# A change to a kernel

A Trainium2 kernel in Tile for eight cores. Each change is traced through the code before it is run; then its result is given, and at the end why.

## The inputs

From the reference program:

~~~python
kernel_name = 'mk_cond_seq_d1_seqx_r2_5cddd0'
~~~

The reference program's inputs, by name, type and shape, before any split over the cores:

~~~text
x: bfloat16 [64, 128, 512]
cond_1024: bfloat16 [64, 512]
L0_cond_norm1_w: bfloat16 [512]
L0_cond_film1_w: bfloat16 [512, 1024]
L0_cond_film1_b: bfloat16 [1024]
L0_cond_q_w: bfloat16 [512, 512]
L0_cond_q_b: bfloat16 [512]
L0_cond_k_w: bfloat16 [512, 512]
L0_cond_k_b: bfloat16 [512]
L0_cond_v_w: bfloat16 [512, 512]
L0_cond_v_b: bfloat16 [512]
L0_cond_proj_w: bfloat16 [512, 512]
L0_cond_proj_b: bfloat16 [512]
L0_cond_norm2_w: bfloat16 [512]
L0_cond_film2_w: bfloat16 [512, 1024]
L0_cond_film2_b: bfloat16 [1024]
L0_cond_mlp_w1: bfloat16 [512, 2048]
L0_cond_mlp_b1: bfloat16 [2048]
L0_cond_mlp_w2: bfloat16 [2048, 512]
L0_cond_mlp_b2: bfloat16 [512]
~~~

## The kernel

This version passes the check below.

~~~python
from concourse import bass, mybir
from concourse.libnrt import (
    PhysicalAddress,
    get_dma_mask_from_physical,
    logical_to_physical_core_id,
)
from concourse.masks import make_identity
P = 128
D = 512
H = 2048
NB = 8
RANKS = [list(range(8))]
BF = mybir.dt.bfloat16
F32 = mybir.dt.float32
ALU = mybir.AluOpType
ACTF = mybir.ActivationFunctionType
AX = mybir.AxisListType
ENG = mybir.EngineType
ALL = ("core_a", "core_b", "hbm")
L = "L0_cond_"
EPS = 1e-6
SCALE = D ** -0.5
def input_shard_spec():
    return {
        "x": (ALL, None, None),
        L + "film1_w": (None, ALL),
        L + "film2_w": (None, ALL),
        L + "k_w": (ALL, None),
        L + "proj_w": (None, ALL),
    }
def route_to_rank0(arm):
    lg = arm.logical
    root = logical_to_physical_core_id(lg - lg % 8, arm.node_id_4 & 1, trn_type="TRN2")
    pa = PhysicalAddress.from_phys(root)
    mask = 0 if lg % 8 == 0 else get_dma_mask_from_physical(arm.pa.phys, root)
    return lg % 8, pa, mask
def kernel(tc, ins, outs):
    nc = tc.nc
    out = outs[0]
    w = {k[len(L):]: v for k, v in ins.items() if k.startswith(L)}
    x_in, cond_in = ins["x"], ins["cond_1024"]
    def after(ins_, dep):
        tc.add_manual_dep(
            ins_.ins, dep.ins.name,
            mybir.DependencyInfo(mybir.DependencyClass.Sync, mybir.DependencyReason.DATA),
            reason="order of loads")
    with (
        tc.tile_pool(name="const", bufs=1) as cp,
        tc.tile_pool(name="work", bufs=2) as wp,
        tc.tile_pool(name="mm", bufs=4, space=bass.MemoryType.PSUM) as pm,
        tc.tile_pool(name="tp", bufs=2, space=bass.MemoryType.PSUM) as pt,
        tc.tile_pool(name="sc", bufs=2, space=bass.MemoryType.PSUM) as psc,
        tc.manual_schedule(),
    ):
        wk = cp.tile([64, D], BF, name="wk")
        wq = cp.tile([P, 4, D], BF, name="wq", tag="ta")
        cond = cp.tile([64, D], BF, name="cond")
        fw = cp.tile([P, 2, 4, P], BF, name="fw")
        xa = [cp.tile([P, 4, D], BF, name="x%d" % h) for h in range(2)]
        wv = cp.tile([P, 4, D], BF, name="wv", tag="tb")
        wpj = cp.tile([P, 4, 64], BF, name="wpj")
        qv = w["q_w"][:, :].rearrange("(t p) d -> p t d", p=P)
        xv = x_in[:, :, :].rearrange("b p d -> p b d")
        nc.sync.dma_start(out=wk[:], in_=w["k_w"][:, :])
        nc.scalar.dma_start(out=wq[:, 0:2], in_=qv[:, 0:2])
        nc.sync.dma_start(out=wq[:, 2:4], in_=qv[:, 2:4])
        nc.scalar.dma_start(out=cond[:], in_=cond_in[:, :])
        nc.sync.dma_start(out=fw[:, 0], in_=w["film1_w"][:, :].rearrange("(t p) f -> p t f", p=P))
        nc.sync.dma_start(out=xa[0][:, 0:2], in_=xv[:, 0:2])
        nc.sync.dma_start(out=xa[0][:, 2:4], in_=xv[:, 2:4])
        nc.sync.dma_start(out=wpj[:], in_=w["proj_w"][:, :].rearrange("(t p) d -> p t d", p=P))
        nc.sync.dma_start(out=wv[:], in_=w["v_w"][:, :].rearrange("(t p) d -> p t d", p=P))
        def rows_tile(names, nm):
            n = sum(w[k].shape[0] // P for k in names)
            t = cp.tile([n, P], BF, name=nm)
            r = 0
            for k in names:
                m = w[k].shape[0] // P
                nc.gpsimd.dma_start(out=t[r:r + m, :], in_=w[k][:].rearrange("(k p) -> k p", p=P))
                at[k] = r
                r += m
            return t, n
        at = {}
        ident = cp.tile([P, P], BF, name="ident")
        make_identity(nc, ident[:])
        veca, na = rows_tile(("q_b", "v_b", "film1_b", "norm1_w"), "veca")
        mhalf = cp.tile([P, 8], F32, name="mhalf")
        nc.vector.memset(mhalf[:], -0.5)
        fr = [cp.tile([P, 8, 8], F32, name="fr%d" % k) for k in range(2)]
        prod = [cp.tile([P, 5, 8, 64], BF, name="prod%d" % k) for k in range(2)]
        def turned(src, nm):
            tps = pt.tile([P, 4, 64], BF, name="tps")
            for t in range(4):
                nc.tensor.transpose(tps[:, t], src[:, t * P:(t + 1) * P], ident[:64, :64])
            c = cp.tile([P, 4, 64], BF, name=nm)
            nc.vector.tensor_copy(c[:], tps[:])
            return c
        def film_shard(k):
            ps = psc.tile([P, 64], F32, name="fps", tag="sps")
            for t in range(4):
                nc.tensor.matmul(ps[:], fw[:, k, t], condT[:, t], start=t == 0, stop=t == 3)
            fl = cp.tile([P, 64], F32, name="fl%d" % k)
            nc.vector.tensor_copy(fl[:], ps[:])
            return fl
        def columns(src, n, nm, dt):
            ps = pt.tile([P, 64], BF, name="tps")
            nc.tensor.transpose(ps[:, :n], src[:], ident[:n, :n])
            c = cp.tile([P, n], dt, name=nm)
            nc.vector.tensor_copy(c[:], ps[:, :n])
            return c
        def turn_block(src, lt, it, eng, pool, tag):
            tps = pool.tile([P, 4, P], BF, name="tw", tag=tag)
            for dt in range(4):
                nc.tensor.transpose(tps[:, dt], src[:, it, dt * P:(dt + 1) * P], ident[:])
            o = lt[:, :, it * P:(it + 1) * P]
            if eng:
                nc.scalar.copy(o, tps[:])
            else:
                nc.vector.tensor_copy(o, tps[:])
        def weight_product(lt, rhs, bias):
            ps = psc.tile([P, 5, 64], F32, name="wps", tag="sps")
            for it in range(4):
                for dt in range(4):
                    nc.tensor.matmul(ps[:, it], lt[:, dt, it * P:(it + 1) * P], rhs[:, dt], start=dt == 0, stop=dt == 3)
            for dt in range(4):
                nc.tensor.matmul(ps[:, 4], bias[:, dt:dt + 1].to_broadcast([P, P]), rhs[:, dt], start=dt == 0, stop=dt == 3)
            return ps
        scl, shf = [None, None], [None, None]
        def film_cols(k, c):
            fb, nw = at["film%d_b" % (k + 1)], at["norm%d_w" % (k + 1)]
            f = cp.tile([P, 8, 8], F32, name="film%d" % k)
            nc.vector.tensor_tensor(f[:], fr[k][:], c[:, fb:fb + 8].unsqueeze(2).to_broadcast([P, 8, 8]), op=ALU.add)
            s = cp.tile([P, 4, 8], F32, name="scl%d" % k)
            nc.vector.scalar_tensor_tensor(s[:], f[:, 0:4], 1.0, c[:, nw:nw + 4].unsqueeze(2).to_broadcast([P, 4, 8]), op0=ALU.add, op1=ALU.mult)
            scl[k], shf[k] = s, f[:, 4:8, :]
        def square_sum(src, acc, dve):
            junk = wp.tile([P, D], BF, name="junk%d" % dve)
            if dve:
                return nc.vector.scalar_tensor_tensor(junk[:], src, 1.0 / D, src, op0=ALU.mult, op1=ALU.mult, accum_out=acc)
            else:
                nc.scalar.activation(junk[:], src, ACTF.Square, scale=float(D ** -0.5), accum_out=acc)
        def rstd_of(ss, n, nm):
            v = cp.tile([P, n], F32, name=nm + "v")
            nc.gpsimd.tensor_scalar(v[:], ss, 1.0, EPS, op0=ALU.mult, op1=ALU.add)
            r = cp.tile([P, n], F32, name=nm)
            nc.gpsimd.tensor_tensor(r[:], v[:], mhalf[:, :n], op=ALU.pow)
            return r
        def scaled(src, rstd):
            xn = wp.tile([P, D], BF, name="xn", bufs=4)
            nc.vector.tensor_scalar(xn[:], src, rstd, None, op0=ALU.mult)
            return xn
        def normed_T(xn, k, b, hT, c, act=False):
            ps = pt.tile([P, 4, P], BF, name="tps")
            for t in range(4):
                nc.tensor.transpose(ps[:, t], xn[:, t * P:(t + 1) * P], ident[:])
            for t in range(4):
                o = hT[:, t, c * P:(c + 1) * P]
                if act:
                    nc.scalar.activation(o, ps[:, t], ACTF.Identity, scale=scl[k][:, t, b:b + 1], bias=shf[k][:, t, b:b + 1])
                else:
                    nc.vector.tensor_scalar(o, ps[:, t], scl[k][:, t, b:b + 1], shf[k][:, t, b:b + 1], op0=ALU.mult, op1=ALU.add)
        hT = [cp.tile([P, 4, D], BF, name="hT%d" % h, tag="h%d" % h) for h in range(2)]
        ss = [cp.tile([P, 4], F32, name="ss%d" % h) for h in range(2)]
        with tc.collective(replica_groups=RANKS, shared_outs=[fr[0][:], fr[1][:], prod[0][:], prod[1][:]], sems=4, stream="exchange") as cc:
            def film_send(k, fl):
                inc = cc.remote_dma_broadcast_einops(fr[k][:], fl[:], remote_sem=cc.sems[k], rearrange="R p (S b) -> S p R b")
                cc.wait_inc(cc.sems[k], inc, acquire=[fr[k][:]])
            def prod_send(k, s):
                inc = cc.remote_dma_broadcast_einops(prod[k][:], s[:], remote_sem=cc.sems[2 + k], repeat="R p t j -> S p t R j")
                cc.wait_inc(cc.sems[2 + k], inc, acquire=[prod[k][:]])
                return cc.last_trigger
            wkT = turned(wk, "wkT")
            wqT = cp.tile([P, 4, D], BF, name="wqT", tag="tc")
            for it in range(4):
                turn_block(wq, wqT, it, it % 2, pm, "mm")
            condT = turned(cond, "condT")
            colsa = columns(veca, na, "colsa", BF)
            film_send(0, film_shard(0))
            ps = weight_product(wqT, wkT, colsa[:, 0:4])
            square_sum(xa[0][:, 0], ss[0][:, 0:1], 0)
            square_sum(xa[0][:, 1], ss[0][:, 1:2], 1)
            rs = [rstd_of(ss[0][:, 0:2], 2, "rs00")]
            sa = cp.tile([P, 5, 64], BF, name="sa")
            made_a = nc.vector.tensor_copy(sa[:], ps[:])
            sent_a = prod_send(0, sa)
            for h in (0, 2):
                after(nc.sync.dma_start(out=xa[1][:, h:h + 2], in_=xv[:, 4 + h:6 + h]), made_a)
            after(nc.sync.dma_start(out=fw[:, 1], in_=w["film2_w"][:, :].rearrange("(t p) f -> p t f", p=P)), made_a)
            square_sum(xa[0][:, 2], ss[0][:, 2:3], 0)
            square_sum(xa[0][:, 3], ss[0][:, 3:4], 1)
            rs.append(rstd_of(ss[0][:, 2:4], 2, "rs02"))
            vecb, nb = rows_tile(("film2_b", "norm2_w", "mlp_b1"), "vecb")
            pb = cp.tile([P, D], BF, name="pb")
            nc.gpsimd.dma_start(out=pb[:], in_=w["proj_b"][:].partition_broadcast(P))
            b2 = cp.tile([P, D], BF, name="b2")
            nc.gpsimd.dma_start(out=b2[:], in_=w["mlp_b2"][:].partition_broadcast(P))
            xn = [scaled(xa[0][:, i], rs[i // 2][:, i % 2:i % 2 + 1]) for i in range(4)]
            film_cols(0, colsa)
            wvT = cp.tile([P, 4, D], BF, name="wvT", tag="td")
            normed_T(xn[0], 0, 0, hT[0], 0)
            normed_T(xn[1], 0, 1, hT[0], 1, True)
            turn_block(wv, wvT, 0, 0, psc, "sps")
            turn_block(wv, wvT, 1, 0, psc, "sps")
            normed_T(xn[2], 0, 2, hT[0], 2)
            normed_T(xn[3], 0, 3, hT[0], 3, True)
            turn_block(wv, wvT, 2, 0, psc, "sps")
            turn_block(wv, wvT, 3, 0, psc, "sps")
            bcol = cp.tile([P, 4], F32, name="bcol")
            for t in range(4):
                junk = wp.tile([P, 2, 64], BF, name="junk2")
                nc.vector.scalar_tensor_tensor(junk[:], prod[0][:, 4, 2 * t:2 * t + 2, :], 1.0, ident[:].rearrange("p (a j) -> p a j", a=2), op0=ALU.mult, op1=ALU.mult, accum_out=bcol[:, t:t + 1])
            gT = [cp.tile([P, 4, D], BF, name="gT%d" % h, tag="ta" if h == 0 else "tc") for h in range(2)]
            def g_tile(hf, jt):
                ps = pm.tile([P, D], F32, name="mm")
                for it in range(4):
                    nc.tensor.matmul(ps[:], prod[0][:, it, 2 * jt:2 * jt + 2, :].rearrange("p r j -> p (r j)"), hT[hf][:, it], start=it == 0, stop=it == 3)
                nc.scalar.activation(gT[hf][:, jt], ps[:], ACTF.Identity, bias=bcol[:, jt:jt + 1])
            gp = [pm.tile([P, D], F32, name="mm") for jt in range(4)]
            for lo in (0, 256):
                for jt in range(4):
                    for it in range(4):
                        nc.tensor.matmul(gp[jt][:, lo:lo + 256], prod[0][:, it, 2 * jt:2 * jt + 2, :].rearrange("p r j -> p (r j)"), hT[0][:, it, lo:lo + 256], start=it == 0, stop=it == 3)
                    if lo:
                        nc.scalar.activation(gT[0][:, jt], gp[jt][:], ACTF.Identity, bias=bcol[:, jt:jt + 1])
                if not lo:
                    ps = weight_product(wvT, wpj, colsa[:, 4:8])
                    sv = cp.tile([P, 5, 64], BF, name="sv")
                    nc.vector.tensor_copy(sv[:], ps[:])
                    sent_v = prod_send(1, sv)
            for i in range(4):
                square_sum(xa[1][:, i], ss[1][:, i:i + 1], 1)
            rs = [rstd_of(ss[1][:, j:j + 2], 2, "rs1%d" % j) for j in (0, 2)]
            film_send(1, film_shard(1))
        w1 = cp.tile([P, 4, H], BF, name="w1")
        for t in range(4):
            after(nc.sync.dma_start(out=w1[:, t], in_=w["mlp_w1"][t * P:(t + 1) * P, :]), sent_v)
        w2 = cp.tile([P, 16, D], BF, name="w2")
        for q in range(4):
            after(nc.sync.dma_start(out=w2[:, 4 * q:4 * q + 4], in_=w["mlp_w2"][512 * q:512 * q + 512, :].rearrange("(t p) d -> p t d", p=P)), sent_v)
        def scores(hf):
            sp = psc.tile([P, 4, P], F32, name="sps", tag="sps")
            for i in range(4):
                for jt in range(4):
                    nc.tensor.matmul(sp[:, i], gT[hf][:, jt, i * P:(i + 1) * P], hT[hf][:, jt, i * P:(i + 1) * P], start=jt == 0, stop=jt == 3)
            mx = wp.tile([P, 4], F32, name="mx")
            nc.vector.reduce_max(mx[:], sp[:], axis=AX.X)
            nmx = wp.tile([P, 4], F32, name="nmx")
            nc.vector.tensor_scalar(nmx[:], mx[:], -SCALE, None, op0=ALU.mult)
            e = wp.tile([P, 4, P], BF, name="e")
            sm = wp.tile([P, 4], F32, name="sm")
            for i in range(4):
                nc.scalar.activation(e[:, i], sp[:, i], ACTF.Exp, bias=nmx[:, i:i + 1], scale=SCALE, accum_out=sm[:, i:i + 1])
            return e, sm
        v = [cp.tile([P, 4, D], BF, name="v%d" % h, tag="tb" if h == 0 else "td") for h in range(2)]
        def values(hf, i):
            ps = pm.tile([P, D], F32, name="mm")
            for it in range(4):
                nc.tensor.matmul(ps[:], hT[hf][:, it, i * P:(i + 1) * P], prod[1][:, it].rearrange("p r j -> p (r j)"), start=it == 0, stop=it == 3)
            nc.scalar.copy(v[hf][:, i], ps[:])
        xb = [cp.tile([P, 4, D], BF, name="xb%d" % h) for h in range(2)]
        def residual(hf):
            for i in range(4):
                nc.gpsimd.tensor_tensor(xb[hf][:, i], xa[hf][:, i], bvp[:].rearrange("p r j -> p (r j)"), op=ALU.add)
        x2 = [cp.tile([P, 4, D], BF, name="x2_%d" % h) for h in range(2)]
        h2T = [None, None]
        ss2 = [cp.tile([P, 4], F32, name="ss2%d" % h) for h in range(2)]
        def attend(hf, e, sm):
            ri = wp.tile([P, 4], F32, name="ri")
            nc.vector.reciprocal(ri[:], sm[:])
            eps = pt.tile([P, 4, P], BF, name="tps")
            for i in range(4):
                nc.tensor.transpose(eps[:, i], e[:, i], ident[:])
            eT = wp.tile([P, 4, P], BF, name="eT")
            nc.vector.tensor_copy(eT[:], eps[:])
            return eT, ri
        def weigh(hf, eT, ri, i):
            ps = pm.tile([P, D], F32, name="mm")
            nc.tensor.matmul(ps[:], eT[:, i], v[hf][:, i], start=True, stop=True)
            nc.vector.scalar_tensor_tensor(x2[hf][:, i], ps[:], ri[:, i:i + 1], xb[hf][:, i], op0=ALU.mult, op1=ALU.add)
        def residual2(hf):
            for i in range(4):
                nc.gpsimd.tensor_tensor(xb[hf][:, i], x2[hf][:, i], b2[:], op=ALU.add)
        g = [cp.tile([P, 16, D], BF, name="gl%d" % hf) for hf in range(2)]
        c1 = at["mlp_b1"]
        def mlp1(hf, hts):
            for ht in hts:
                ps = pm.tile([P, D], F32, name="mm")
                for t in range(4):
                    nc.tensor.matmul(ps[:], w1[:, t, ht * P:(ht + 1) * P], h2T[hf][:, t], start=t == 0, stop=t == 3)
                nc.scalar.activation(g[hf][:, ht], ps[:], ACTF.Gelu, bias=colsb[:, c1 + ht:c1 + ht + 1])
        def mlp2(hf, i, lo, hi):
            ps = pm.tile([P, D], F32, name="mm")
            for ht in range(16):
                nc.tensor.matmul(ps[:, :hi - lo], g[hf][:, ht, i * P:(i + 1) * P], w2[:, ht, lo:hi], start=ht == 0, stop=ht == 15)
            o = xb[hf][:, i, lo:hi]
            nc.vector.tensor_tensor(o, ps[:, :hi - lo], o, op=ALU.add)
            return o
        xn = [scaled(xa[1][:, i], rs[i // 2][:, i % 2:i % 2 + 1]) for i in range(4)]
        normed_T(xn[0], 0, 4, hT[1], 0)
        normed_T(xn[1], 0, 5, hT[1], 1, True)
        bvp = cp.tile([P, 8, 64], BF, name="bvp")
        nc.vector.tensor_tensor(bvp[:], prod[1][:, 4], pb[:].rearrange("p (r j) -> p r j", r=8), op=ALU.add)
        residual(0)
        e0, sm0 = scores(0)
        values(0, 0)
        normed_T(xn[2], 0, 6, hT[1], 2)
        values(0, 1)
        normed_T(xn[3], 0, 7, hT[1], 3)
        values(0, 2)
        values(0, 3)
        at0 = attend(0, e0, sm0)
        colsb = columns(vecb, nb, "colsb", F32)
        film_cols(1, colsb)
        g_tile(1, 0)
        rs = []
        for i in range(4):
            weigh(0, *at0, i)
            square_sum(x2[0][:, i], ss2[0][:, i:i + 1], 0)
            if i % 2:
                rs.append(rstd_of(ss2[0][:, i - 1:i + 1], 2, "rt0%d" % i))
                g_tile(1, 1 + i // 2)
        g_tile(1, 3)
        xn = [scaled(x2[0][:, i], rs[i // 2][:, i % 2:i % 2 + 1]) for i in range(4)]
        residual(1)
        h2T[0] = cp.tile([P, 4, D], BF, name="h2T0", tag="h0")
        normed_T(xn[0], 1, 0, h2T[0], 0)
        values(1, 0)
        e1, sm1 = scores(1)
        for i in range(1, 4):
            normed_T(xn[i], 1, i, h2T[0], i)
            values(1, i)
        mlp1(0, range(0, 2))
        at1 = attend(1, e1, sm1)
        mlp1(0, range(2, 3))
        rs = []
        for i in range(4):
            weigh(1, *at1, i)
            if i % 2:
                mlp1(0, range(3 + i // 2, 4 + i // 2))
                for j in (i - 1, i):
                    square_sum(x2[1][:, j], ss2[1][:, j:j + 1], 1)
                rs.append(rstd_of(ss2[1][:, i - 1:i + 1], 2, "rt1%d" % i))
        residual2(0)
        residual2(1)
        xn = [scaled(x2[1][:, i], rs[i // 2][:, i % 2:i % 2 + 1]) for i in range(4)]
        mlp1(0, range(5, 10))
        h2T[1] = cp.tile([P, 4, D], BF, name="h2T1", tag="h1")
        for i in range(4):
            normed_T(xn[i], 1, 4 + i, h2T[1], i)
            mlp1(0, range(10 + i, 11 + i))
        mlp1(0, range(14, 16))
        outv = out[:, :, :].rearrange("(r c) p d -> c p r d", r=8)
        ga = cp.tile([P, 7, NB, D], BF, name="ga")
        chunks = []
        for hf in range(2):
            if hf:
                mlp1(1, range(16))
            for i in range(4):
                b = 4 * hf + i
                for lo, hi in ((0, D),) if b < 6 else ((0, D // 2), (D // 2, D)):
                    chunks.append((b, lo, hi, mlp2(hf, i, lo, hi)))
        with tc.collective(replica_groups=RANKS, shared_outs=[ga[:]], sems=len(chunks), stream="gather") as cc:
            for arm in tc.SwitchCoreId([ENG.Pool, ENG.SP], n=256):
                rank, root, mask = route_to_rank0(arm)
                if rank:
                    for k, (b, lo, hi, o) in enumerate(chunks):
                        cc.remote_dma(ga[:, rank - 1, b, lo:hi], o, remote_sem=cc.sems[k],
                                      pid=root.pnc, routing_id=root.rid, dma_engine_mask=mask)
                else:
                    cc.wait_entry_barrier(synchronizes=[ga[:]])
                    per = sum(bin(m).count("1") for m in incoming(arm))
                    for k, (b, lo, hi, o) in enumerate(chunks):
                        nc.sync.dma_start(out=outv[b, :, 0, lo:hi], in_=o)
                        cc.wait_inc(cc.sems[k], per, acquire=[ga[:, :, b, lo:hi]])
                        nc.sync.dma_start(out=outv[b, :, 1:8, lo:hi], in_=ga[:, :, b, lo:hi])
def incoming(arm):
    lg = arm.logical
    for r in range(1, 8):
        src = logical_to_physical_core_id(lg - lg % 8 + r, arm.node_id_4 & 1, trn_type="TRN2")
        yield get_dma_mask_from_physical(src, arm.pa.phys)
~~~

## The check

Each version is built for the chip and then run in the instruction-level simulator with its race detector on. The run must end, and the outputs must be finite and agree with the reference within bounds. A version can fail by a data race, a semaphore race, a deadlock, NaN or inf, wrong values, a read of memory that it has not written, or a refusal by the build. The simulator fills memory that was never written with NaN and refuses most reads of bytes that still belong to an earlier tile. Tile gives a tile its slot at its first write; tiles of one tag take their slots in the order in which the code first writes them, while other ready work may be reordered; a deadlock over slots is found when the kernel is built. The race detector takes semaphore waits and drains, with what follows from them, as order. Queue order serves between TensorE's matmuls and transposes, except in the row-tile case below; on another engine it does not order a compute instruction's write after an earlier compute instruction's read, whatever the distance. It also counts as data races, when nothing orders them, two engines on one PSUM bank and 32-partition quadrant, reads included; two matmuls from different row tiles of one tiling mode into one bank and quadrant; and two Pool instructions in which different Q7 cores both read or both write the same 16 partitions, the cores being counted from each operand's start partition. A wait on an engine's compute instruction covers its earlier compute instructions. Most reads of SBUF or PSUM bytes last written under another tensor's name are refused, padding included.

## Change 1, to the kernel above

~~~diff
--- before.py
+++ after.py
@@ -84,8 +84,6 @@
         ident = cp.tile([P, P], BF, name="ident")
         make_identity(nc, ident[:])
         veca, na = rows_tile(("q_b", "v_b", "film1_b", "norm1_w"), "veca")
-        mhalf = cp.tile([P, 8], F32, name="mhalf")
-        nc.vector.memset(mhalf[:], -0.5)
         fr = [cp.tile([P, 8, 8], F32, name="fr%d" % k) for k in range(2)]
         prod = [cp.tile([P, 5, 8, 64], BF, name="prod%d" % k) for k in range(2)]
         def turned(src, nm):
@@ -141,18 +139,20 @@
                 nc.scalar.activation(junk[:], src, ACTF.Square, scale=float(D ** -0.5), accum_out=acc)
         def rstd_of(ss, n, nm):
             v = cp.tile([P, n], F32, name=nm + "v")
-            nc.gpsimd.tensor_scalar(v[:], ss, 1.0, EPS, op0=ALU.mult, op1=ALU.add)
-            r = cp.tile([P, n], F32, name=nm)
-            nc.gpsimd.tensor_tensor(r[:], v[:], mhalf[:, :n], op=ALU.pow)
-            return r
+            nc.gpsimd.tensor_scalar(v[:], ss, EPS, -0.5, op0=ALU.add, op1=ALU.pow)
+            return v
         def scaled(src, rstd):
             xn = wp.tile([P, D], BF, name="xn", bufs=4)
             nc.vector.tensor_scalar(xn[:], src, rstd, None, op0=ALU.mult)
             return xn
+        def turn_tokens(xn, pool, tag):
+            ps = pool.tile([P, 4, P], BF, name="tps", tag=tag)
+            for t in range(4):
+                nc.tensor.transpose(ps[:, t], xn[:, t * P:(t + 1) * P], ident[:])
+            return ps
         def normed_T(xn, k, b, hT, c, act=False):
-            ps = pt.tile([P, 4, P], BF, name="tps")
-            for t in range(4):
-                nc.tensor.transpose(ps[:, t], xn[:, t * P:(t + 1) * P], ident[:])
+            film_out(turn_tokens(xn, pt, "tps"), k, b, hT, c, act)
+        def film_out(ps, k, b, hT, c, act=False):
             for t in range(4):
                 o = hT[:, t, c * P:(c + 1) * P]
                 if act:
@@ -194,17 +194,15 @@
             nc.gpsimd.dma_start(out=pb[:], in_=w["proj_b"][:].partition_broadcast(P))
             b2 = cp.tile([P, D], BF, name="b2")
             nc.gpsimd.dma_start(out=b2[:], in_=w["mlp_b2"][:].partition_broadcast(P))
-            xn = [scaled(xa[0][:, i], rs[i // 2][:, i % 2:i % 2 + 1]) for i in range(4)]
+            xn = [scaled(xa[0][:, i], rs[0][:, i:i + 1]) for i in range(2)]
             film_cols(0, colsa)
-            wvT = cp.tile([P, 4, D], BF, name="wvT", tag="td")
             normed_T(xn[0], 0, 0, hT[0], 0)
             normed_T(xn[1], 0, 1, hT[0], 1, True)
-            turn_block(wv, wvT, 0, 0, psc, "sps")
-            turn_block(wv, wvT, 1, 0, psc, "sps")
-            normed_T(xn[2], 0, 2, hT[0], 2)
-            normed_T(xn[3], 0, 3, hT[0], 3, True)
-            turn_block(wv, wvT, 2, 0, psc, "sps")
-            turn_block(wv, wvT, 3, 0, psc, "sps")
+            xn = [scaled(xa[0][:, i], rs[1][:, i - 2:i - 1]) for i in range(2, 4)]
+            late = [turn_tokens(xn[i], psc, "sps") for i in range(2)]
+            film_out(late[0], 0, 2, hT[0], 2)
+            film_out(late[1], 0, 3, hT[0], 3, True)
+            wvT = cp.tile([P, 4, D], BF, name="wvT", tag="td")
             bcol = cp.tile([P, 4], F32, name="bcol")
             for t in range(4):
                 junk = wp.tile([P, 2, 64], BF, name="junk2")
@@ -216,19 +214,30 @@
                     nc.tensor.matmul(ps[:], prod[0][:, it, 2 * jt:2 * jt + 2, :].rearrange("p r j -> p (r j)"), hT[hf][:, it], start=it == 0, stop=it == 3)
                 nc.scalar.activation(gT[hf][:, jt], ps[:], ACTF.Identity, bias=bcol[:, jt:jt + 1])
             gp = [pm.tile([P, D], F32, name="mm") for jt in range(4)]
-            for lo in (0, 256):
-                for jt in range(4):
-                    for it in range(4):
-                        nc.tensor.matmul(gp[jt][:, lo:lo + 256], prod[0][:, it, 2 * jt:2 * jt + 2, :].rearrange("p r j -> p (r j)"), hT[0][:, it, lo:lo + 256], start=it == 0, stop=it == 3)
-                    if lo:
-                        nc.scalar.activation(gT[0][:, jt], gp[jt][:], ACTF.Identity, bias=bcol[:, jt:jt + 1])
-                if not lo:
-                    ps = weight_product(wvT, wpj, colsa[:, 4:8])
-                    sv = cp.tile([P, 5, 64], BF, name="sv")
-                    nc.vector.tensor_copy(sv[:], ps[:])
-                    sent_v = prod_send(1, sv)
-            for i in range(4):
-                square_sum(xa[1][:, i], ss[1][:, i:i + 1], 1)
+            def g0_part(lo, jt):
+                for it in range(4):
+                    nc.tensor.matmul(gp[jt][:, lo:lo + 256], prod[0][:, it, 2 * jt:2 * jt + 2, :].rearrange("p r j -> p (r j)"), hT[0][:, it, lo:lo + 256], start=it == 0, stop=it == 3)
+                if lo:
+                    nc.scalar.activation(gT[0][:, jt], gp[jt][:], ACTF.Identity, bias=bcol[:, jt:jt + 1])
+            g0_part(0, 0)
+            g0_part(0, 1)
+            turn_block(wv, wvT, 0, 0, pt, "tps")
+            turn_block(wv, wvT, 1, 1, pt, "tps")
+            g0_part(0, 2)
+            g0_part(0, 3)
+            square_sum(xa[1][:, 0], ss[1][:, 0:1], 0)
+            turn_block(wv, wvT, 2, 0, pt, "tps")
+            turn_block(wv, wvT, 3, 1, pt, "tps")
+            square_sum(xa[1][:, 1], ss[1][:, 1:2], 1)
+            square_sum(xa[1][:, 2], ss[1][:, 2:3], 0)
+            square_sum(xa[1][:, 3], ss[1][:, 3:4], 1)
+            g0_part(256, 0)
+            ps = weight_product(wvT, wpj, colsa[:, 4:8])
+            sv = cp.tile([P, 5, 64], BF, name="sv")
+            nc.vector.tensor_copy(sv[:], ps[:])
+            sent_v = prod_send(1, sv)
+            for jt in range(1, 4):
+                g0_part(256, jt)
             rs = [rstd_of(ss[1][:, j:j + 2], 2, "rs1%d" % j) for j in (0, 2)]
             film_send(1, film_shard(1))
         w1 = cp.tile([P, 4, H], BF, name="w1")
~~~

### Trace

1. The hunks, in order.
 - Hunk 1 drops `mhalf`, a [P, 8] F32 tile, and its DVE memset.
 - Hunk 2a: `rstd_of` becomes one Pool `tensor_scalar` (add EPS, pow -0.5) and returns tile `v`; tile `r` goes.
 - Hunk 2b: `normed_T` splits into `turn_tokens(xn, pool, tag)` and `film_out(ps, ...)`.
 - Hunk 3: `xn` for xa[0] is made two at a time. The second pair is transposed into `psc` tag "sps" as `late[0]`, `late[1]`. The four wv turns leave this place, and the `wvT` tile() call moves down.
 - Hunk 4: the loop over `lo` becomes `g0_part(lo, jt)` calls. The wv turns go between them through `pt` tag "tps", alternating DVE and ACT. The xa[1] square sums move earlier, alternating ACT and DVE. The second weight product and `prod_send(1, sv)` follow `g0_part(256, 0)`.

2. Is `mhalf` still read anywhere? Its only reader was `nc.gpsimd.tensor_tensor(r[:], v[:], mhalf[:, :n], op=ALU.pow)`, which goes too. No dangling name remains.

3. Is the new `rstd_of` the same value? Old: v = ss*1.0 + EPS, then v^-0.5. New: `op0=ALU.add` with EPS, then `op1=ALU.pow` with -0.5, which is (ss+EPS)^-0.5. Operand order holds, since the stream is the base of the power. Input and output are [P, n] F32 in SBUF, so Pool touches no PSUM. Pool already ran pow as a tensor op and a two-op `tensor_scalar`; this is the first time both meet with an immediate exponent. The Trainium skill does not say which ALU ops Pool's form takes; nothing printed forbids it. All callers (`rs00`, `rs02`, `rs1x`, `rt0x`, `rt1x`) index columns 0 and 1 of a [P, 2] tile, which `v` is. Names `rs00v` and so on stay distinct. Removing the second Pool instruction removes a dependency and adds none. All operands start at partition 0, so no two Q7 cores touch the same partitions.

4. Indices of the second pair. `rs[1][:, i - 2:i - 1]` for i=2 gives 0:1, for i=3 gives 1:2. `rs[1]` is "rs02", from `ss[0][:, 2:4]`, so column 0 is token block 2. The new list is `xn[0]`, `xn[1]` for blocks 2 and 3; `late[0]` goes to `film_out(late[0], 0, 2, hT[0], 2)` and `late[1]` to b=3, c=3. Block, batch and column agree. Four xn slots hold four tiles, so even unreleased earlier ones do not block.

5. Tags of `pt`. Could `tag="tps"` open a second tag and exceed PSUM? The pools are mm 4, tp 2, sc 2, which is 8 banks, all there are. In the passing code the untagged tiles are held in variables `tps`, `ps` and `eps`, all with `name="tps"`. Separate tags per variable would need at least 6 banks in tp and 12 overall, so the tag there follows the name. The explicit "tps" is the same tag and the total stays 8.

6. Slots of "sps", in first-write order: fps of film 0, wps of wq, late0, late1, wps of wv, fps of film 1, then scores. Both late tiles are open together, on two slots. late0 needs fps0 released by its DVE copy to `fl0`; late1 needs wps released by the `sa` copy. Both copies stand earlier on DVE than anything that waits on late. Next, wps of wv needs late0 released by the DVE `film_out`; fps1 needs late1 released by the ACT `film_out`. Both precede in their queues, and neither waits on anything later on PE. No cycle.

7. Slots of "tps" around the wv turns.
 - PE order: tokens 0, tokens 1 (pt), late0, late1 (psc), g0(0,0), g0(0,1), turn 0, turn 1, g0(0,2), g0(0,3), turn 2, turn 3, g0(256,0), the product.
 - DVE: film_out of block 0, scaled 2 and 3, film_out late0, four bcol ops, copy 0, copy 2, square sums 1 and 3, `sv`.
 - ACT: film_out of block 1, film_out late1, copy 1, square sum 0, copy 3, square sum 2, gT activation.
 - Turn 2 needs turn 0's slot, released by copy 0, ahead of which DVE holds, after film_out late0, only bcol; bcol needs prod[0] from peers, as does g0(0,0).
 - Turn 3 needs copy 1 on ACT, ahead of which nothing waits on a later PE instruction. Square sum 0 waits for the xa[1] load, which depends on `made_a` and nothing later. No cycle closes.

8. Does every matmul read written data? `g0_part(0, jt)` reads hT[0] columns 0:256, from blocks 0 and 1, written before. `g0_part(256, jt)` reads 256:512, from blocks 2 and 3, written by the two late film_outs. `weight_product(wvT, ...)` reads all of wvT; the turns write columns it*128 to it*128+127 for it=0..3, all before it. `wvT` (tag "td") is first written at turn 0, and v[1], its partner in the tag, only at `values(1, 0)`. wv (tag "tb") is last read at turn 3, before v[0]'s first write in `values(0, 0)`.

9. Accumulation in gp. Each gp[jt] is a whole bank. The low half runs start to stop for it=0..3, and the high half starts later with `start=True`. That clears the written bits of the bank but not the data, by the Trainium skill's PSUM page, and the low group has already ended. Nothing accumulates into the low half again. Trips (0,0), (0,3), (256,0), (256,3) all fit. The skipped order `for jt in range(1, 4)` with the earlier `g0_part(256, 0)` covers all four jt.

10. Bank collisions. Activation of gp[0] on ACT follows gp[0]'s last matmul, while PE moves to "sps". DVE reads late0 while PE writes late1 in another bank and ACT reads late1 in its own. Copies 0 and 1 read separate tps slots; turns 2 and 3 rewrite them after the tile release. No bank has two engines at once.

11. Square sums. xa[1] columns 0 and 2 go to ACT (scale D^-0.5, squared gives x²/D), 1 and 3 to DVE (1/D times x times x): equal quantities. Each writes its own column of ss[1] and its own junk tag of two slots. Both engines' writes are tile-tracked before `rstd_of(ss[1][:, j:j + 2], ...)`, as ss[0] was mixed.

12. Exchange semaphores. Sends stay in the order film 0, prod 0, prod 1, film 1 with sems 0, 2, 3, 1 and one increment group each. `prod_send(1, sv)` waits for peers whose own send needs only film 0 and prod 0 from others, so no ring of waits forms. `sent_v` is set before the w1 and w2 loads use it. The removed blocks carried no waits that are not carried again. Is film 1 displaced? `film_send(1, film_shard(1))` keeps its place after the rest.

13. Weighing. Space shrinks, slots and order close, and values agree. The riskiest new access is the pair of late tiles holding both "sps" slots; `film_out(late[0], 0, 2, hT[0], 2)` and its ACT twin release them before the wv product. The remaining doubt is Pool's `tensor_scalar` with pow. The forecast is a pass.

Verdict before the run: it passes the check (chance of passing: 89 in 100).

### Result

The version was refused by the build.

~~~text
AssertionError: tensor_scalar on nc.gpsimd: op0=add and op1=pow must each be one of bypass, add, subtract, mult, max, min, is_equal, is_gt, is_ge, is_le, is_lt, the Pool engine's TENSOR_SCALAR op set (neuron-cc: NCC_IXCG966 "Instruction engine check failed (Pool)"; a bit-vector op pair is a Vector-engine-only form there, NCC_IBIR766). not_equal and the bit-vector ops run on nc.vector.tensor_scalar; divide, pow, mod and abs_max on neither engine's tensor_scalar
~~~

## Trying a fix

The message says that a Pool `tensor_scalar` must take both ops from a set with add and mult in it but not pow, and that pow runs on neither engine's `tensor_scalar`. Change 1 rewrote the line in `rstd_of` to `nc.gpsimd.tensor_scalar(v[:], ss, EPS, -0.5, op0=ALU.add, op1=ALU.pow)`; its op0=add is legal and its op1=pow is not. The first call, for `rs00`, already meets the refusal. Moving the line to `nc.vector` would not cure it. The passing kernel raised to -0.5 with a Pool `tensor_tensor` against `mhalf`, which the change also dropped. This repair supplies the sum by legal ops and the power by that `tensor_tensor`, so `mhalf` and its memset return. All five uses share `rstd_of`; no other printed `tensor_scalar` uses pow. The reordering of the change stays.

~~~diff
--- before.py
+++ after.py
@@ -85,4 +85,6 @@
         make_identity(nc, ident[:])
         veca, na = rows_tile(("q_b", "v_b", "film1_b", "norm1_w"), "veca")
+        mhalf = cp.tile([P, 8], F32, name="mhalf")
+        nc.vector.memset(mhalf[:], -0.5)
         fr = [cp.tile([P, 8, 8], F32, name="fr%d" % k) for k in range(2)]
         prod = [cp.tile([P, 5, 8, 64], BF, name="prod%d" % k) for k in range(2)]
@@ -140,6 +142,8 @@
         def rstd_of(ss, n, nm):
             v = cp.tile([P, n], F32, name=nm + "v")
-            nc.gpsimd.tensor_scalar(v[:], ss, EPS, -0.5, op0=ALU.add, op1=ALU.pow)
-            return v
+            nc.gpsimd.tensor_scalar(v[:], ss, 1.0, EPS, op0=ALU.mult, op1=ALU.add)
+            r = cp.tile([P, n], F32, name=nm)
+            nc.gpsimd.tensor_tensor(r[:], v[:], mhalf[:, :n], op=ALU.pow)
+            return r
         def scaled(src, rstd):
             xn = wp.tile([P, D], BF, name="xn", bufs=4)
~~~

Mult with add is in the printed set, and the pow `tensor_tensor` is the one that passed before, so the refusal goes. SBUF returns to the earlier total. The build stopped before it judged the reordering: two `late` tiles on the two "sps" slots, wv turns through "tps", and `g0_part` calls around the second send. Their first writes and releases follow the queues without a cycle, and PSUM stays at eight banks. A hidden race there is the remaining risk, and a small one. Chance of passing: 90 in 100.

The patched version passed the check.

The pass confirms that mult with add in `tensor_scalar` and pow in `tensor_tensor` build on Pool, and that the reordered transposes and products run clean beside them; the patched version was not run on a chip. The patch cures the fault for the check. It gives up the one-instruction `rstd_of` and the removal of `mhalf`.

## Why change 1 failed

The rule that decides the case comes from the build's own message: an op is accepted for an instruction on an engine, not for the engine as a whole. The check looks only at the op pair, so no shape, schedule or data could have made the call legal. Before the change these lines were protected because the power was a separate `tensor_tensor` with a tensor exponent, and only the scale and the sum went through `tensor_scalar`.

On a chip. The build refuses this version, so no program exists and nothing reaches a chip.

The trace in hindsight. Step 3 went wrong. It noted that "this is the first time both meet with an immediate exponent" and added that "nothing printed forbids it", so silence was taken as permission. It also let an op accepted in `tensor_tensor` count in favour of the same op in `tensor_scalar`. Step 13 kept this as "The remaining doubt" and still forecast a pass.

The passing code held a hint: a [P, 8] tile filled with -0.5 exists only so that `nc.gpsimd.tensor_tensor(r[:], v[:], mhalf[:, :n], op=ALU.pow)` can take a constant exponent as a tensor, which an immediate would make needless. That suggests the restriction without proving it; the op list itself appears only in the message.

Steps 6, 7 and 8 argue that the slots close and that reads follow writes, and the patched version, which keeps that order, passes. Step 12 is wrong that `prod_send(1, sv)` "waits for peers": its `cc.wait_inc` only declares the coming count and holds no engine, and later accesses of `prod[1]` on this core wait for it. The conclusion that no ring of waits forms is not harmed.

To carry over. When an edit folds an op into an engine's two-op `tensor_scalar`, check that op against that instruction's own set on that engine, since the same op in `tensor_tensor` shows nothing about it: `tensor_scalar` takes no pow on Pool or on the Vector engine. A constant tile that exists only to feed such an op is a reason to suspect the immediate form.
